# Retiming of the second chunk's x transposes and first-layernorm work, and a new order of Pool's jobs within a place

A Trainium2 kernel in raw Bass, reviewed for correctness before it was run.

## The reference

~~~python
import numpy as np
import jax
import jax.numpy as jnp
def _softmax(x, axis=-1):
    return jax.nn.softmax(x, axis=axis)
def _gelu(x):
    return jax.nn.gelu(x, approximate=True)
def _silu(x):
    return jax.nn.silu(x)
def _sigmoid(x):
    return jax.nn.sigmoid(x)
def _layernorm(x, axis=-1, eps=1e-05):
    m = jnp.mean(x, axis=axis, keepdims=True)
    v = jnp.var(x, axis=axis, keepdims=True)
    return (x - m) / jnp.sqrt(v + eps)
def _scatter_add(tgt, idx, src, axis=0):
    return tgt.at[idx].add(src)
def _segment_sum(src, seg, n):
    return jax.ops.segment_sum(src, seg, n)
kernel_name = 'mk_xattn_ffn_d1_seqx_r8_0ba293'
def setup_inputs(seed: int=0):
    np.random.seed(seed)
    _w = jnp.asarray
    def _rec_inputs():
        import jax
        import jax.numpy as jnp
        _rk = jax.random.key(seed)
        x = -0.000125 + 0.9999 * jax.random.normal(jax.random.fold_in(_rk, 1), (32, 64, 512), jnp.float32)
        _lenS = 64 - jax.random.randint(jax.random.fold_in(_rk, 7), (32,), 0, max(1, 64 // 4) + 1, jnp.int32)
        _lenS2 = 64 - jax.random.randint(jax.random.fold_in(_rk, 8), (32,), 0, max(1, 64 // 4) + 1, jnp.int32)
        _ctx_4096P = jax.random.normal(jax.random.fold_in(_rk, 11), (32, 16, 512), jnp.float32)
        _ctx_4096c = jax.random.dirichlet(jax.random.fold_in(_rk, 511), 0.3 * jnp.ones((16,), jnp.float32), (32, 64))
        _ctx_4096t = jnp.einsum('bsk,bkd->bsd', _ctx_4096c, _ctx_4096P)
        _ctx_4096t = _ctx_4096t * jax.lax.rsqrt(jnp.mean(jnp.square(_ctx_4096t)) + 1e-12) * 0.953939
        ctx_4096 = -1.52775e-05 + 0.999936 * (_ctx_4096t + 0.3 * jax.random.normal(jax.random.fold_in(_rk, 611), (32, 64, 512), jnp.float32))
        return (x, ctx_4096)
    x, ctx_4096 = _rec_inputs()
    def _L0_xattn_setup():
        import jax, jax.numpy as jnp
        import numpy as np
        NUM_HEADS = 8
        def _proj(W, b, x):
            return jnp.einsum('oi,bil->bol', W, x) + b[:, None]
        key = jax.random.key(seed)
        ks = jax.random.split(key, 11)
        B, D, L = (16, 64, 512)
        s = 1.0 / np.sqrt(D).astype(np.float32)
        return {'x_query': jax.random.normal(ks[0], (B, D, L), jnp.float32), 'x_key': jax.random.normal(ks[1], (B, D, L), jnp.float32), 'x_value': jax.random.normal(ks[2], (B, D, L), jnp.float32), 'Wq': jax.random.normal(ks[3], (D, D), jnp.float32) * s, 'bq': jax.random.normal(ks[4], (D,), jnp.float32) * 0.01, 'Wk': jax.random.normal(ks[5], (D, D), jnp.float32) * s, 'bk': jax.random.normal(ks[6], (D,), jnp.float32) * 0.01, 'Wv': jax.random.normal(ks[7], (D, D), jnp.float32) * s, 'bv': jax.random.normal(ks[8], (D,), jnp.float32) * 0.01, 'Wo': jax.random.normal(ks[9], (D, D), jnp.float32) * s, 'bo': jax.random.normal(ks[10], (D,), jnp.float32) * 0.01}
    _L0_xattn_all = _L0_xattn_setup()
    _L0_xattn_in = {k: v for k, v in _L0_xattn_all.items() if k in ('Wq', 'bq', 'Wk', 'bk', 'Wv', 'bv', 'Wo', 'bo')}
    del _L0_xattn_all
    def _L0_ffn_setup():
        import jax, jax.numpy as jnp
        import numpy as np
        GROUP_SIZE = 128
        def dequantize(imatrix, scales, zeros, group_size, out_dtype):
            rs = jnp.repeat(scales, group_size, axis=0)
            rz = jnp.repeat(zeros, group_size, axis=0)
            return ((imatrix.astype(rs.dtype) - rz.astype(rs.dtype)) * rs).astype(out_dtype)
        key = jax.random.key(seed)
        ks = jax.random.split(key, 10)
        H, I, G = (512, 1792, GROUP_SIZE)
        B, S = (4, 256)
        x = jax.random.normal(ks[0], (B, S, H), dtype=jnp.float32)
        gate_w = jax.random.randint(ks[1], (H, I), 0, 16, dtype=jnp.int32)
        gate_z = jax.random.randint(ks[2], (H // G, I), 0, 16, dtype=jnp.int32)
        gate_s = jax.random.uniform(ks[3], (H // G, I), dtype=jnp.float32) * 0.01
        up_w = jax.random.randint(ks[4], (H, I), 0, 16, dtype=jnp.int32)
        up_z = jax.random.randint(ks[5], (H // G, I), 0, 16, dtype=jnp.int32)
        up_s = jax.random.uniform(ks[6], (H // G, I), dtype=jnp.float32) * 0.01
        down_w = jax.random.randint(ks[7], (I, H), 0, 16, dtype=jnp.int32)
        down_z = jax.random.randint(ks[8], (I // G, H), 0, 16, dtype=jnp.int32)
        down_s = jax.random.uniform(ks[9], (I // G, H), dtype=jnp.float32) * 0.01
        return {'x': x, 'gate_w': gate_w, 'gate_z': gate_z, 'gate_s': gate_s, 'up_w': up_w, 'up_z': up_z, 'up_s': up_s, 'down_w': down_w, 'down_z': down_z, 'down_s': down_s}
    _L0_ffn_all = _L0_ffn_setup()
    _L0_ffn_in = {k: v for k, v in _L0_ffn_all.items() if k in ('gate_w', 'gate_z', 'gate_s', 'up_w', 'up_z', 'up_s', 'down_w', 'down_z', 'down_s')}
    del _L0_ffn_all
    return {'x': x, 'ctx_4096': ctx_4096, 'L0_xattn_Wq': _L0_xattn_in['Wq'], 'L0_xattn_bq': _L0_xattn_in['bq'], 'L0_xattn_Wk': _L0_xattn_in['Wk'], 'L0_xattn_bk': _L0_xattn_in['bk'], 'L0_xattn_Wv': _L0_xattn_in['Wv'], 'L0_xattn_bv': _L0_xattn_in['bv'], 'L0_xattn_Wo': _L0_xattn_in['Wo'], 'L0_xattn_bo': _L0_xattn_in['bo'], 'L0_ffn_gate_w': _L0_ffn_in['gate_w'], 'L0_ffn_gate_z': _L0_ffn_in['gate_z'], 'L0_ffn_gate_s': _L0_ffn_in['gate_s'], 'L0_ffn_up_w': _L0_ffn_in['up_w'], 'L0_ffn_up_z': _L0_ffn_in['up_z'], 'L0_ffn_up_s': _L0_ffn_in['up_s'], 'L0_ffn_down_w': _L0_ffn_in['down_w'], 'L0_ffn_down_z': _L0_ffn_in['down_z'], 'L0_ffn_down_s': _L0_ffn_in['down_s']}
def reference(x, ctx_4096, L0_xattn_Wq, L0_xattn_bq, L0_xattn_Wk, L0_xattn_bk, L0_xattn_Wv, L0_xattn_bv, L0_xattn_Wo, L0_xattn_bo, L0_ffn_gate_w, L0_ffn_gate_z, L0_ffn_gate_s, L0_ffn_up_w, L0_ffn_up_z, L0_ffn_up_s, L0_ffn_down_w, L0_ffn_down_z, L0_ffn_down_s):
    import jax
    import jax.numpy as jnp
    def _L0_xattn_ref(x_query, x_key, x_value, Wq, bq, Wk, bk, Wv, bv, Wo, bo):
        import jax, jax.numpy as jnp
        import numpy as np
        NUM_HEADS = 8
        def _proj(W, b, x):
            return jnp.einsum('oi,bil->bol', W, x) + b[:, None]
        B, D, L = x_query.shape
        h = NUM_HEADS
        Lh = L // h
        q = _proj(Wq, bq, x_query)
        k = _proj(Wk, bk, x_key)
        v = _proj(Wv, bv, x_value)
        qh = q.reshape(B, D, h, Lh).transpose(2, 0, 1, 3)
        kh = k.reshape(B, D, h, Lh).transpose(2, 0, 1, 3)
        vh = v.reshape(B, D, h, Lh).transpose(2, 0, 1, 3)
        scale = 1.0 / jnp.sqrt(jnp.asarray(Lh, x_query.dtype))
        scores = jnp.einsum('hbdk,hbek->hbde', qh, kh) * scale
        p = jax.nn.softmax(scores, axis=-1)
        xh = jnp.einsum('hbde,hbek->hbdk', p, vh)
        x = xh.transpose(1, 2, 0, 3).reshape(B, D, L)
        return _proj(Wo, bo, x)
    def _L0_ffn_ref(x, gate_w, gate_z, gate_s, up_w, up_z, up_s, down_w, down_z, down_s):
        import jax, jax.numpy as jnp
        import numpy as np
        GROUP_SIZE = 128
        def dequantize(imatrix, scales, zeros, group_size, out_dtype):
            rs = jnp.repeat(scales, group_size, axis=0)
            rz = jnp.repeat(zeros, group_size, axis=0)
            return ((imatrix.astype(rs.dtype) - rz.astype(rs.dtype)) * rs).astype(out_dtype)
        dt = x.dtype
        gate_proj = dequantize(gate_w, gate_s, gate_z, GROUP_SIZE, dt)
        up_proj = dequantize(up_w, up_s, up_z, GROUP_SIZE, dt)
        down_proj = dequantize(down_w, down_s, down_z, GROUP_SIZE, dt)
        gate = jax.nn.silu(jnp.dot(x, gate_proj))
        up = jnp.dot(x, up_proj)
        return jnp.dot(gate * up, down_proj)
    x = x + _L0_xattn_ref(_layernorm(x, axis=-1), ctx_4096, ctx_4096, L0_xattn_Wq, L0_xattn_bq, L0_xattn_Wk, L0_xattn_bk, L0_xattn_Wv, L0_xattn_bv, L0_xattn_Wo, L0_xattn_bo)
    x = x + _L0_ffn_ref(_layernorm(x, axis=-1), L0_ffn_gate_w, L0_ffn_gate_z, L0_ffn_gate_s, L0_ffn_up_w, L0_ffn_up_z, L0_ffn_up_s, L0_ffn_down_w, L0_ffn_down_z, L0_ffn_down_s)
    return x
_drawn_inputs = setup_inputs
def setup_inputs(seed=0):
    import zlib
    import numpy as np
    out = dict(_drawn_inputs(seed))
    spreads = {}
    factors = {'L0_xattn_bq': 22.105, 'L0_xattn_bk': 8.0, 'L0_xattn_bv': 8.0, 'L0_xattn_bo': 6.107}
    for name, (base, spread) in spreads.items():
        noise = np.random.default_rng([zlib.crc32(name.encode()), seed]).standard_normal(out[name].shape)
        drawn = base * np.exp(spread * noise) if base else spread * noise
        out[name] = jnp.asarray(drawn.astype(out[name].dtype))
    for name, factor in factors.items():
        out[name] = (out[name] * factor).astype(out[name].dtype)
    return out
~~~

## The kernel before

This version passed the check below.

Parts that the change does not touch are left out, as marked.

~~~python
from contextlib import ExitStack
import concourse.bass as bass
from concourse import mybir
F32 = mybir.dt.float32
F32R = mybir.dt.float32r
I32 = mybir.dt.int32
ALU = mybir.AluOpType
ACT = mybir.ActivationFunctionType
AX_X = mybir.AxisListType.X
P = 128
EPS = 1e-5
def xattn_ffn(nc, x, ctx, Wq, bq, Wk, bk, Wv, bv, Wo, bo,
              gate_w, gate_z, gate_s, up_w, up_z, up_s, down_w, down_z, down_s, out):
    B, D, L = x.shape
    Lh = 64
    NC = L // P
    NT = B * D // P
    I = gate_w.shape[1]
    NG = L // P
    NI = I // P
    CT = 4
    NCH = NT // CT
    CR = CT * P
    NS = NCH * NI
    SCALE = 1.0 / Lh ** 0.5
    assert 2 * D == P and L == 512 and CT == NC == NG and NI % 2 == 0 and down_w.shape == (I, L)
    PRE = CT
    def step_at(q):
        n, r = (2 * (q // 8), q % 8) if q % 2 == 0 else (2 * ((q - 3) // 8) + 1, (q - 3) % 8)
        return (n, r // 2) if 0 <= n < NS else None
    def down_at(q):
        return divmod(q - LATE, NC) if 0 <= q - LATE < NC * NS else None
    LATE = 11
    PLACES = 4 * NS + LATE
    PER = 4 * NI
    burst_after = {1: ("SV", PRE)}
    x_after, y_after, ln1_after = {}, {}, {}
    for c in range(NCH - 1):
        q0, t0 = PER * c + (4 if c == 0 else 0), CT * (c + 1)
        for q, kind, j in ((1, "QK", 1), (5, "M", 0), (8, "SV", 1), (12, "QK", 2), (16, "MA", 1), (19, "SV", 2),
                           (23, "QK", 3), (27, "MA", 2), (30, "SV", 3), (34, "QK", 4), (38, "MA", 3), (41, "A", 3),
                           (45, "SV", 4)):
            if t0 + j < NT:
                burst_after[q0 + q] = (kind, t0 + j)
        for j, q in enumerate((22, 33, 44, 48)):
            x_after[q0 + q] = t0 + j
        for j, q in ((1, -4), (2, 6), (3, 15), (4, 26)):
            if t0 + j < NT:
                ln1_after[q0 + q] = t0 + j
    for c in range(1, NCH):
        for i, q in enumerate((18, 29, 37, 40)):
            y_after[PER * c + q] = CT * (c - 1) + i
    qk_after = {q: t for q, (kind, t) in burst_after.items() if kind == "QK"}
    sv_after = {q: t for q, (kind, t) in burst_after.items() if kind == "SV"}
    mix_after = {q: t for q, (kind, t) in burst_after.items() if kind in ("M", "MA")}
    res_after = {q: t - (kind == "MA") for q, (kind, t) in burst_after.items() if kind in ("A", "MA")}
    burst_seq = [burst_after[q] for q in sorted(burst_after)]
    before = {k: p for p, k in zip([("A", PRE - 1)] + burst_seq, burst_seq)}
    ring = [("X", t) for t in range(PRE)]
    for q in range(PLACES):
        if down_at(q):
            n, b = down_at(q)
            ring.append(("D", n, b))
            if n == NS - 1 and b >= 1:
                ring.append(("YB", b - 1))
        if q in x_after:
            ring.append(("X", x_after[q]))
        if q in y_after:
            ring.append(("Y", y_after[q]))
    ring.append(("YB", NC - 1))
    slot = {u: i for i, u in enumerate(ring)}
    wide = slot["D", *down_at(PER * (NCH - 1))]
    wide += (2 - wide) % 4
    pieces = []
    for i in range(NI // 2):
        pieces += [("gu", 0, i), ("gu", 1, i)]
        if i >= 1:
            pieces.append(("d", 0, i - 1))
    pieces.append(("d", 0, NI // 2 - 1))
    piece_at = {p: k for k, p in enumerate(pieces)}
    NP = len(pieces)
    EARLY = 4
    piece_after = {q: EARLY + i for i, q in enumerate((0, 2, 4, 9, 11, 14, 19, 21, 25, 27, 32, 33, 37, 38, 43, 44, 47))}
    half_after = {q + 1: k for q, k in piece_after.items()}
    assert len(piece_after) == NP - EARLY
    def by_vector(k):
        return k >= 8 and k % 2 == 0
    def zeros_at(k):
        return k % 4 if k < 8 else 2 + k % 2
    zeros_so_far = [sum(zeros_at(i) == zeros_at(k) for i in range(k + 1)) for k in range(NP)]
    def zeros_last(k):
        return max((i for i in range(k) if zeros_at(i) == zeros_at(k)), default=None)
    def ready(k):
        v = sum(by_vector(i) for i in range(k + 1))
        return v, k + 1 - v
    with ExitStack() as keep:
        def sem(name):
            return keep.enter_context(nc.semaphore(name))
        def sb(name, shape, dt=F32, stack=keep):
            return stack.enter_context(nc.sbuf_tensor(name, shape, dt))
        x_sb = sb("x_sb", [P, NT, L])
        xT = sb("xT", [P, 2, 2, NG, CR], F32R)
        with ExitStack() as s1:
            wgu_in = sb("wgu_in", [P, 2, NG, I], I32, s1)
            wd_in = sb("wd_in", [P, NI, L], I32, s1)
        wgu = sb("wgu", [P, 2, NG, I], F32R)
        wd = sb("wd", [P, NI, L], F32R)
        with ExitStack() as s2:
            z_in = sb("z_in", [P, 4, 2 * CR], I32, s2)
        yT0 = sb("yT0", [P, NC, CR])
        yT1 = sb("yT1", [P, NC, CR])
        yT = [yT0, yT1]
        with ExitStack() as s3:
            ctx_pre = sb("ctx_pre", [P, PRE, L], F32, s3)
        hr = sb("hr", [P, 2, 2, CR], F32R)
        with ExitStack() as s4:
            sg = sb("sg", [P, 2, NG, NI], F32, s4)
            ab = sb("ab", [P, 2, NG, NI], F32, s4)
            sp_ = sb("sp_", [P, 2, NG, NI], F32, s4)
            fl = sb("fl", [P, 2, NI], F32, s4)
            big = sb("big", [P, 2, NG, NI], I32, s4)
        t_sb = sb("t_sb", [P, 2, CR])
        u_sb = sb("u_sb", [P, CR])
        ctx_sb = sb("ctx_sb", [P, 2, L])
        xn = sb("xn", [P, 2, L])
        xn2 = sb("xn2", [P, 2, L])
        wraw = xn2[0:D, 0, 0:4 * D].rearrange("o (m i) -> o m i", m=4)
        s_raw = xn2[:, 1, 0:2 * P].rearrange("r (a p) -> r a p", a=2)
        qkT = sb("qkT", [P, 2, 2 * NC * D])
        v_sb = sb("v_sb", [P, 2, 2, 4 * Lh])
        e_sb = sb("e_sb", [P, 2, NC, D])
        aT = sb("aT", [P, 2, 4 * D])
        ident = sb("ident", [P, P])
        wT = sb("wT", [P, 4, D])
        warm = sb("warm", [P, 1])
        bqk_in = sb("bqk_in", [P, 2, D])
        bqk = sb("bqk", [P, 2, NC, D])
        bvo = sb("bvo", [P, 2])
        ratio = sb("ratio", [P, 2, NG - 1, NI])
        half_g = sb("half_g", [P, NI])
        last_u = sb("last_u", [P, NI])
        sd = sb("sd", [P, NI, NC])
        st6 = sb("st6", [P, 2, 6])
        mv = sb("mv", [P, 2, NT, 2])
        ve = sb("ve", [P, 2, NT])
        rs = sb("rs", [P, 2, NT])
        nm = sb("nm", [P, 2, NT])
        power = sb("power", [P, 1])
        mx = sb("mx", [P, 2 * NC])
        sm = sb("sm", [P, 2 * NC])
        ri = sb("ri", [P, 2 * NC])
        banks = keep.enter_context(nc.psum_tensor("banks", [P, 8, 512], F32))
        G_BANK, U_BANK, RING_BANK = (0, 2), (1, 3), 4
        s_wsm, s_wsm2, s_bias, s_bx, s_bvo, s_sc, s_id, s_warm = (
            sem(n) for n in ("s_wsm", "s_wsm2", "s_bias", "s_bx", "s_bvo", "s_sc", "s_id", "s_warm"))
        s_x = [sem(f"s_xin{t}") for t in range(NT)]
        s_ctxp = [sem(f"s_ctxp{t}") for t in range(PRE)]
        s_ctx = [sem(f"s_ctx{i}") for i in range(2)]
        s_w = [sem(f"s_w{k}") for k in range(NP)]
        s_zp = [sem(f"s_zp{i}") for i in range(4)]
        s_dif, s_deqa, s_deqv = sem("s_dif"), sem("s_deqa"), sem("s_deqv")
        s_tr, s_wT, s_prep, s_scl = sem("s_tr"), sem("s_wT"), sem("s_prep"), sem("s_scl")
        s_st = [sem(f"s_st{m}") for m in range(2)]
        s_ag = [sem(f"s_ag{m}") for m in range(2)]
        s_ve = [sem(f"s_ve{m}") for m in range(2)]
        s_rs = [sem(f"s_rs{m}") for m in range(2)]
        s_nm = [sem(f"s_nm{m}") for m in range(2)]
        s_xn, s_xnp, s_xn2, s_xn2p, s_pr = (sem(n) for n in ("s_xn", "s_xnp", "s_xn2", "s_xn2p", "s_pr"))
        s_bQK, s_bS, s_bV, s_bM, s_bA = (sem(n) for n in ("s_bQK", "s_bS", "s_bV", "s_bM", "s_bA"))
        s_qk, s_mx, s_sub, s_exp, s_sum, s_ri, s_p = (
            sem(n) for n in ("s_qk", "s_mx", "s_sub", "s_exp", "s_sum", "s_ri", "s_p"))
        s_v, s_aT, s_x1 = sem("s_v"), sem("s_aT"), sem("s_x1")
        s_full, s_free, s_xhi = sem("s_full"), sem("s_free"), sem("s_xhi")
        s_G = [sem(f"s_G{i}") for i in range(2)]
        s_U = [sem(f"s_U{i}") for i in range(2)]
        s_Gs = [sem(f"s_Gs{i}") for i in range(2)]
        s_Us = [sem(f"s_Us{i}") for i in range(2)]
        s_tanh, s_gt, s_uf, s_h, s_hi, s_lo = (
            sem(n) for n in ("s_tanh", "s_gt", "s_uf", "s_h", "s_hi", "s_lo"))
        s_out = sem("s_out")
        def tiles(a):
            return a.rearrange("b d l -> (b d) l").rearrange("(t p) l -> p t l", p=P)
        xf, cf, of = tiles(x), tiles(ctx), tiles(out)
        def ctx_of(t):
            return ctx_pre[:, t, :] if t < PRE else ctx_sb[:, t % 2, :]
        def wait_ctx(eng, t):
            if t < PRE:
                eng.wait_ge(s_ctxp[t], 16)
            else:
                eng.wait_ge(s_ctx[t % 2], 16 * ((t - PRE) // 2 + 1))
        def pair(kind, t):
            if kind == "QK":
                return 0 if t <= PRE else 6
            return 2 if t < PRE and kind == "S" else 6
        def blocks(bank):
            return banks[:, bank, :].rearrange("p (c r) -> p c r", c=NC)
        def unit_bank(u):
            if slot[u] < PRE:
                return RING_BANK
            return RING_BANK + slot[u] % (2 if slot[u] < wide else 4)
        def freed_for(u):
            s = slot[u]
            if s < PRE:
                return s
            return s - 1 if s < wide else min(s - 1, wide) if s < wide + 4 else s - 3
        def piece_of(gu, d, k):
            where, m, i = pieces[k]
            return gu[:, m, :, 2 * i * P:(2 * i + 2) * P] if where == "gu" else d[:, 2 * i:2 * i + 2, :]
        def piece_z(k):
            zt = z_in[:, zeros_at(k), :]
            return zt.rearrange("p (g n) -> p g n", g=NG if pieces[k][0] == "gu" else 2)
        def wait_weights(eng, k):
            v, a = ready(k)
            if v:
                eng.wait_ge(s_deqv, 2 * v)
            eng.wait_ge(s_deqa, a)
        def wait_zeros(eng, k):
            eng.wait_ge(s_zp[zeros_at(k)], 16 * zeros_so_far[k])
        def flat(a):
            return a[:, :, :, :].rearrange("p m g t -> p (m g t)")
        block = keep.enter_context(nc.Block())
        @block.sync
        def _(sync):
            def load_x(t):
                sync.dma_start(x_sb[:, t, :], xf[:, t, :]).then_inc(s_x[t], 16)
            def load_ctx(t):
                if t < PRE:
                    sync.dma_start(ctx_pre[:, t, :], cf[:, t, :]).then_inc(s_ctxp[t], 16)
                    return
                if t >= PRE + 2:
                    sync.wait_ge(s_bV, t - 1)
                sync.dma_start(ctx_sb[:, t % 2, :], cf[:, t, :]).then_inc(s_ctx[t % 2], 16)
            def load_w(k):
                where, m, i = pieces[k]
                if where == "gu":
                    w = (gate_w, up_w)[m][:, 2 * i * P:(2 * i + 2) * P]
                else:
                    w = down_w[2 * i * P:(2 * i + 2) * P, :]
                sync.dma_start(piece_of(wgu_in, wd_in, k), w.rearrange("(g p) n -> p g n", p=P)).then_inc(s_w[k], 16)
            def load_zeros(k):
                where, m, i = pieces[k]
                last = zeros_last(k)
                if last is not None and by_vector(last):
                    sync.wait_ge(s_deqv, 2 * ready(last)[0])
                elif last is not None:
                    sync.wait_ge(s_dif, ready(last)[1])
                if where == "gu":
                    z = (gate_z, up_z)[m][:, 2 * i * P:(2 * i + 2) * P]
                else:
                    z = down_z[2 * i:2 * i + 2, :]
                sync.dma_start(piece_z(k), z.partition_broadcast(P)).then_inc(s_zp[zeros_at(k)], 16)
            CTX_AT = {9: PRE + 2, 11: PRE + 3, 15: PRE + 4, 18: PRE + 5}
            load_x(0)
            load_ctx(0)
            for m, v in enumerate((bq, bk)):
                sync.dma_start(bqk_in[:, m, :],
                               v.rearrange("(a o) -> a o", a=1).partition_broadcast(P)).then_inc(s_bias, 16)
            load_x(1)
            sync.dma_start(s_raw[0:NG * NI, 0, :], gate_s.rearrange("g (t p) -> (g t) p", p=P)).then_inc(s_sc, 16)
            sync.dma_start(s_raw[NG * NI:2 * NG * NI, 0, :],
                           up_s.rearrange("g (t p) -> (g t) p", p=P)).then_inc(s_sc, 16)
            sync.dma_start(s_raw[0:NI * NC, 1, :], down_s.rearrange("g (t p) -> (g t) p", p=P)).then_inc(s_sc, 16)
            load_ctx(1)
            load_x(2)
            load_w(0)
            load_zeros(0)
            load_ctx(2)
            load_x(3)
            load_w(1)
            load_zeros(1)
            load_ctx(3)
            load_x(PRE)
            load_ctx(PRE)
            for k in range(2, NP):
                load_w(k)
                if k == 3:
                    load_x(PRE + 1)
                    load_ctx(PRE + 1)
                if k in CTX_AT:
                    load_ctx(CTX_AT[k])
                load_zeros(k)
                if 4 <= k < 4 + NT - PRE - 2:
                    load_x(PRE - 2 + k)
            for c in range(1, NCH):
                for t in range(CT * c + 6, min(CT * c + 10, NT)):
                    load_ctx(t)
                for t in range(CT * (c - 1), CT * c):
                    sync.wait_ge(s_free, slot["Y", t] + 1)
                    sync.dma_start(of[:, t, :], x_sb[:, t, :]).then_inc(s_out, 16)
            for b in range(NC):
                sync.wait_ge(s_free, slot["YB", b] + 1)
                cols = slice(b * P, (b + 1) * P)
                sync.dma_start(of[:, NT - CT:, cols], x_sb[:, NT - CT:, cols]).then_inc(s_out, 16)
            sync.wait_ge(s_out, 16 * NT)
        @block.gpsimd
        def _(pool):
            pool.memset(ident[:, :], 0.0).then_inc(s_id, 1)
            pool.wait_ge(s_id, 1)
            pool.affine_select(out=ident[:, :], in_=ident[:, :], compare_op=ALU.not_equal, fill=1.0,
                               base=0, pattern=[[-1, P]], channel_multiplier=1).then_inc(s_id, 1)
            pool.memset(power[:, :], -0.5).then_inc(s_id, 1)
            for h in range(2):
                for m, v in enumerate((bv, bo)):
                    pool.dma_start(bvo[h * D:(h + 1) * D, m:m + 1],
                                   v.rearrange("(o a) -> o a", a=1)).then_inc(s_bvo, 16)
            pool.wait_ge(s_id, 3)
            def rstd(m, t):
                pool.wait_ge(s_ve[m], t + 1)
                pool.tensor_tensor(rs[:, m, t:t + 1], ve[:, m, t:t + 1], power[:, :], ALU.pow).then_inc(s_rs[m], 1)
            def weigh(t):
                pool.wait_ge(s_ri, t + 1)
                e = e_sb[:, :, :, :].rearrange("p h c e -> p (h c) e")
                pool.tensor_tensor(e, e, ri[:, :].unsqueeze(2).to_broadcast([P, 2 * NC, D]), ALU.mult).then_inc(s_p, 1)
            def norm1(t):
                pool.wait_ge(s_nm[0], t + 1)
                pool.wait_ge(s_bQK, t - 1)
                pool.tensor_scalar(xn[:, t % 2, :], x_sb[:, t, :], rs[:, 0, t:t + 1], nm[:, 0, t:t + 1],
                                   ALU.mult, ALU.add).then_inc(s_xnp, 1)
            def norm2(t):
                pool.wait_ge(s_nm[1], t + 1)
                pool.wait_ge(s_full, slot["X", t - 2] + 1)
                pool.tensor_scalar(xn2[:, t % 2, :], x_sb[:, t, :], rs[:, 1, t:t + 1], nm[:, 1, t:t + 1],
                                   ALU.mult, ALU.add).then_inc(s_xn2p, 1)
            def less_zeros(k):
                pool.wait_ge(s_w[k], 16)
                wait_zeros(pool, k)
                pool.tensor_tensor(piece_of(wgu_in, wd_in, k), piece_of(wgu_in, wd_in, k), piece_z(k),
                                   ALU.subtract).then_inc(s_dif, 1)
            def product(n):
                h = t_sb[:, n % 2, :]
                pool.wait_ge(s_gt, n + 1)
                pool.wait_ge(s_uf, n + 1)
                pool.tensor_tensor(h, h, u_sb[:, :], ALU.mult).then_inc(s_h, 1)
            def high(n):
                pool.wait_ge(s_h, n + 1)
                if n >= 2:
                    pool.wait_ge(s_full, slot["D", n - 2, NC - 1] + 1)
                else:
                    pool.wait_ge(s_bV, PRE)
                pool.tensor_copy(hr[:, n % 2, 0, :], t_sb[:, n % 2, :]).then_inc(s_hi, 1)
            def low(n):
                pool.wait_ge(s_hi, n + 1)
                pool.tensor_tensor(hr[:, n % 2, 1, :], t_sb[:, n % 2, :], hr[:, n % 2, 0, :].bitcast(F32),
                                   ALU.subtract).then_inc(s_lo, 1)
            rstd(0, 0)
            rstd(0, 1)
            pool.wait_ge(s_bias, 32)
            pool.tensor_copy(bqk[:, :, :, :], bqk_in[:, :, :].unsqueeze(2).to_broadcast([P, 2, NC, D])).then_inc(s_bx, 1)
            rstd(0, 2)
            for j in range(PRE):
                weigh(j)
                if j >= 1:
                    rstd(1, j - 1)
                if j + 3 <= PRE:
                    rstd(0, j + 3)
                if j < PRE - 1:
                    less_zeros(j)
            rstd(1, PRE - 1)
            less_zeros(PRE - 1)
            for q in range(PLACES):
                at = step_at(q)
                if at and at[1] == NG - 1:
                    product(at[0])
                    if at[0] < NS - 1:
                        high(at[0])
                    low(at[0])
                if q - 4 in sv_after:
                    weigh(sv_after[q - 4])
                if q - 1 in res_after:
                    rstd(1, res_after[q - 1])
                if q - 3 in res_after:
                    norm2(res_after[q - 3])
                if q in ln1_after:
                    rstd(0, ln1_after[q])
                if q - 2 in ln1_after:
                    norm1(ln1_after[q - 2])
                if q in piece_after and not by_vector(piece_after[q]):
                    less_zeros(piece_after[q])
        @block.scalar
        def _(act):
            def load(s, dst, src):
                act.dma_start(dst, src).then_inc(s, 16)
            act.wait_ge(s_warm, 1)
            act.activation(warm[:, :], warm[:, :], ACT.Exp)
            load(s_wsm, wraw[:, 0, :], Wq)
            load(s_wsm, wraw[:, 1, :], Wk)
            load(s_wsm2, wraw[:, 2, :], Wv)
            load(s_wsm2, wraw[:, 3, :], Wo)
            def normalise(dst, m, t):
                act.wait_ge(s_nm[m], t + 1)
                return act.activation(dst, x_sb[:, t, :], ACT.Identity, bias=nm[:, m, t:t + 1],
                                      scale=rs[:, m, t:t + 1])
            def norm1(t):
                if t >= 2:
                    act.wait_ge(s_bQK, t - 1)
                normalise(xn[:, t % 2, :], 0, t).then_inc(s_xn, 1)
            def norm2(t):
                if t < 2:
                    act.wait_ge(s_tr, t + 2)
                else:
                    act.wait_ge(s_full, slot["X", t - 2] + 1)
                normalise(xn2[:, t % 2, :], 1, t).then_inc(s_xn2, 1)
            def take_v(t):
                act.wait_ge(s_bV, t + 1)
                if t >= PRE:
                    act.wait_ge(s_bS, t + 1)
                if t >= 2:
                    act.wait_ge(s_bA, t - 1)
                act.activation(v_sb[:, t % 2, :, :], banks[:, 6:8, 256:512], ACT.Identity,
                               bias=bvo[:, 0:1]).then_inc(s_v, 1)
            def power_of(t):
                act.wait_ge(s_sub, t + 1)
                act.activation(e_sb[:, :, :, :], e_sb[:, :, :, :], ACT.Exp, scale=SCALE).then_inc(s_exp, 1)
            def take_a(t):
                act.wait_ge(s_bM, t + 1)
                if t >= 1:
                    act.wait_ge(s_bA, t)
                if t >= PRE:
                    act.wait_ge(s_x1, t)
                act.copy(aT[:, :, :], banks[:, 6:8, 0:256]).then_inc(s_aT, 1)
            def take_x(t):
                act.wait_ge(s_full, slot["X", t] + 1)
                c = t // CT
                if c >= 2:
                    act.wait_ge(s_U[1], 2 * NI * (c - 1))
                cols = slice(t % CT * P, (t % CT + 1) * P)
                act.copy(xT[:, c % 2, 0, :, cols], blocks(unit_bank(("X", t)))).then_inc(s_xhi, 1)
            def convert(k):
                act.wait_ge(s_dif, ready(k)[1])
                act.copy(piece_of(wgu, wd, k), piece_of(wgu_in, wd_in, k)).then_inc(s_deqa, 1)
            def rescale(n, g):
                it = n % NI
                for bank, full, done, m in ((G_BANK[n % 2], s_G, s_Gs, 0), (U_BANK[n % 2], s_U, s_Us, 1)):
                    act.wait_ge(full[n % 2], NG * (n // 2) + g + 1)
                    act.activation(banks[:, bank, :], banks[:, bank, :], ACT.Copy,
                                   scale=ratio[:, m, g, it:it + 1]).then_inc(done[n % 2], 1)
            def gate(n):
                it = n % NI
                act.wait_ge(s_G[n % 2], NG * (n // 2 + 1))
                if n >= 2:
                    act.wait_ge(s_lo, n - 1)
                act.activation(t_sb[:, n % 2, :], banks[:, G_BANK[n % 2], :], ACT.Tanh,
                               scale=half_g[:, it:it + 1]).then_inc(s_tanh, 1)
            def take_u(n):
                it = n % NI
                act.wait_ge(s_U[n % 2], NG * (n // 2 + 1))
                if n >= 1:
                    act.wait_ge(s_h, n)
                act.activation(u_sb[:, :], banks[:, U_BANK[n % 2], :], ACT.Copy,
                               scale=last_u[:, it:it + 1]).then_inc(s_uf, 1)
            def high(n):
                act.wait_ge(s_h, n + 1)
                act.wait_ge(s_full, slot["D", n - 2, NC - 1] + 1)
                act.copy(hr[:, n % 2, 0, :], t_sb[:, n % 2, :]).then_inc(s_hi, 1)
            norm1(0)
            norm1(1)
            act.wait_ge(s_bvo, 64)
            for j in range(PRE):
                power_of(j)
                if j + 2 <= PRE:
                    norm1(j + 2)
                take_v(j)
                if j >= 2:
                    take_x(j - 2)
                if j >= 1:
                    convert(j - 1)
                take_a(j)
                if j >= 1:
                    norm2(j - 1)
            take_x(PRE - 2)
            norm2(PRE - 1)
            take_x(PRE - 1)
            convert(PRE - 1)
            act.wait_ge(s_prep, 1)
            for q in range(PLACES):
                at = step_at(q)
                if at and at[1] < NG - 1:
                    rescale(*at)
                elif at:
                    gate(at[0])
                    take_u(at[0])
                    if at[0] == NS - 1:
                        high(at[0])
                if q in sv_after:
                    take_v(sv_after[q])
                if q - 3 in sv_after:
                    power_of(sv_after[q - 3])
                if q - 1 in mix_after:
                    take_a(mix_after[q - 1])
                if q in x_after:
                    take_x(x_after[q])
                if q - 4 in piece_after and not by_vector(piece_after[q - 4]):
                    convert(piece_after[q - 4])
        @block.tensor
        def _(pe):
            HALVES = [slice(i * D, (i + 1) * D) for i in range(2)]
            TURNS = [(0, 0), (0, 1), (1, 0), (1, 1)]
            def project(t):
                at = pair("QK", t)
                wait_ctx(pe, t)
                if t <= PRE:
                    pe.wait_ge(s_xn, t + 1)
                else:
                    pe.wait_ge(s_xnp, t - PRE)
                for m, src in enumerate((xn[:, t % 2, :], ctx_of(t))):
                    for c in range(NC):
                        for b, hp in TURNS:
                            r, k = HALVES[b], HALVES[hp]
                            h = 2 * c + hp
                            mm = pe.matmul(banks[k, at + b, (m * NC + c) * D:(m * NC + c + 1) * D],
                                           src[r, h * Lh:(h + 1) * Lh], wT[r, m, :], start=True, stop=True)
                mm.then_inc(s_bQK, 1)
            def score(t):
                at = pair("S", t)
                pe.wait_ge(s_qk, 2 * (t + 1))
                for c in range(NC):
                    for hp, b in TURNS:
                        r, o = HALVES[hp], HALVES[b]
                        mm = pe.matmul(banks[o, at + hp, c * D:(c + 1) * D], qkT[r, b, c * D:(c + 1) * D],
                                       qkT[r, b, (NC + c) * D:(NC + c + 1) * D], start=True, stop=True)
                mm.then_inc(s_bS, 1)
            def values(t):
                wait_ctx(pe, t)
                for b, g in TURNS:
                    r, o = HALVES[b], HALVES[g]
                    mm = pe.matmul(banks[o, 6 + b, 256:512], wT[r, 2, :], ctx_of(t)[r, g * 256:(g + 1) * 256],
                                   start=True, stop=True)
                mm.then_inc(s_bV, 1)
            def mix(t):
                pe.wait_ge(s_p, t + 1)
                for j in range(NC):
                    for b, g in TURNS:
                        r, o = HALVES[b], HALVES[g]
                        h = NC * g + j
                        mm = pe.matmul(banks[o, 6 + b, j * D:(j + 1) * D], e_sb[r, h % 2, h // 2, :], wT[r, 3, :],
                                       start=True, stop=True)
                mm.then_inc(s_bM, 1)
            def apply(t):
                at = pair("A", t)
                pe.wait_ge(s_aT, t + 1)
                pe.wait_ge(s_v, t + 1)
                for j in range(NC):
                    for g, b in TURNS:
                        r, o = HALVES[g], HALVES[b]
                        mm = pe.matmul(banks[o, at + g, 256 + j * Lh:256 + (j + 1) * Lh],
                                       aT[r, b, j * D:(j + 1) * D], v_sb[r, t % 2, b, j * Lh:(j + 1) * Lh],
                                       start=True, stop=True)
                mm.then_inc(s_bA, 1)
            def free_slot(u):
                if freed_for(u) > 0:
                    pe.wait_ge(s_free, freed_for(u))
                if slot[u] == wide:
                    pe.wait_ge(s_x1, NT)
                return banks[:, unit_bank(u), :]
            def turn_x(t):
                bank = free_slot(("X", t))
                if t < PRE:
                    pe.wait_ge(s_xn2, t + 1)
                else:
                    pe.wait_ge(s_xn2p, t - PRE + 1)
                for g in range(NG):
                    mm = pe.transpose(bank[:, g * P:(g + 1) * P], xn2[:, t % 2, g * P:(g + 1) * P], ident[:, :])
                mm.then_inc(s_full, 1)
            def turn_y(t):
                c, i = divmod(t, CT)
                bank = free_slot(("Y", t))
                pe.wait_ge(s_free, slot["D", NI * (c + 1) - 1, NC - 1] + 1)
                for b in range(NC):
                    mm = pe.transpose(bank[:, b * P:(b + 1) * P], yT[c % 2][:, b, i * P:(i + 1) * P], ident[:, :])
                mm.then_inc(s_full, 1)
            def turn_last(b):
# ... lines 572 to 609 left out
            def wait_burst(kind, t):
# ... lines 611 to 615 left out
                elif kind == "A":
                    pe.wait_ge(s_x1, t + 1)
                else:
                    pe.wait_ge(s_aT, t + 1)
            pe.wait_ge(s_id, 2)
# ... lines 621 to 639 left out
            for j in range(PRE):
# ... lines 641 to 646 left out
                if j == 0:
                    pe.wait_ge(s_wT, 2)
                else:
                    pe.wait_ge(s_x1, j)
                values(j)
# ... lines 652 to 661 left out
            for q in range(PLACES):
# ... lines 663 to 673 left out
                if q in burst_after:
# ... lines 675 to 681 left out
                    elif kind == "A":
                        apply(t)
                    else:
                        if kind == "MA":
                            apply(t - 1)
# ... lines 687 to 689 left out
        def _(dve):
            def stats(m, t):
                if m == 0:
                    dve.wait_ge(s_x[t], 16)
                else:
                    dve.wait_ge(s_x1, t + 1)
                dve.bn_stats(st6[:, m, :], x_sb[:, t, :]).then_inc(s_st[m], 1)
# ... lines 697 to 747 left out
            def less_zeros(k, half):
                dve.wait_ge(s_w[k], 16)
                wait_zeros(dve, k)
                n = (NG if pieces[k][0] == "gu" else 2) // 2
                g = slice(half * n, (half + 1) * n)
                dve.tensor_tensor(piece_of(wgu, wd, k)[:, g, :], piece_of(wgu_in, wd_in, k)[:, g, :],
# ... lines 754 to 784 left out
            def take_down(n, b):
# ... lines 786 to 790 left out
                if it == 0:
                    if c <= 1 and b == 0:
                        wait_weights(dve, NP - 1 if c else 5)
                    dve.tensor_scalar(y, bank, sd[:, it, b:b + 1], None, ALU.mult).then_inc(s_free, 1)
                    return
# ... lines 796 to 822 left out
            for j in range(PRE):
# ... lines 824 to 830 left out
                if j == 0:
                    divide()
                    dve.wait_ge(s_bvo, 64)
                else:
                    residual(j - 1)
                invert(j)
# ... lines 837 to 851 left out
            for q in range(PLACES):
# ... lines 853 to 866 left out
                if q - 2 in qk_after:
                    take_qk(qk_after[q - 2], 1)
                if q - 1 in sv_after:
                    most(sv_after[q - 1])
                if q - 2 in sv_after:
                    less_max(sv_after[q - 2])
                if q - 4 in sv_after:
                    invert(sv_after[q - 4])
                if q in res_after:
                    residual(res_after[q])
                if q - 1 in res_after:
                    stats(1, res_after[q - 1])
                if q - 2 in res_after:
                    shift(1, res_after[q - 2])
                if q in ln1_after:
                    stats(0, ln1_after[q])
                if q - 1 in ln1_after:
                    shift(0, ln1_after[q - 1])
                if q in piece_after and by_vector(piece_after[q]):
                    less_zeros(piece_after[q], 0)
# ... lines 887 to 889 left out
_INS = ["x", "ctx_4096", "L0_xattn_Wq", "L0_xattn_bq", "L0_xattn_Wk", "L0_xattn_bk", "L0_xattn_Wv", "L0_xattn_bv",
        "L0_xattn_Wo", "L0_xattn_bo", "L0_ffn_gate_w", "L0_ffn_gate_z", "L0_ffn_gate_s", "L0_ffn_up_w",
        "L0_ffn_up_z", "L0_ffn_up_s", "L0_ffn_down_w", "L0_ffn_down_z", "L0_ffn_down_s"]
def kernel(**inputs):
# ... lines 894 to 898 left out
    for name in _INS:
        a = np.ascontiguousarray(inputs[name])
        arrays[f"in_{name}"] = a
        args.append(nc.dram_tensor(f"in_{name}", a.shape, mybir.dt.from_np(a.dtype), kind="ExternalInput").ap())
    out = nc.dram_tensor("out", arrays["in_x"].shape, F32, kind="ExternalOutput").ap()
# ... lines 904 to 906 left out
~~~

## The change

The change retunes the hand-written schedule that runs attention bursts for the next chunk underneath the FFN steps. In the first chunk's period the x transposes of tiles 4 and 5 move later, and the first layernorm of each period's leading tile starts two places earlier so that its projection never waits. On the Pool engine the normalisations and the softmax weighting now come ahead of the FFN product and its high/low split, so that the attention chain is served first.

~~~diff
--- before.py
+++ after.py
@@ -41,11 +41,11 @@
                            (23, "QK", 3), (27, "MA", 2), (30, "SV", 3), (34, "QK", 4), (38, "MA", 3), (41, "A", 3),
                            (45, "SV", 4)):
             if t0 + j < NT:
                 burst_after[q0 + q] = (kind, t0 + j)
-        for j, q in enumerate((22, 33, 44, 48)):
+        for j, q in enumerate((29, 40, 44, 48) if c == 0 else (22, 33, 44, 48)):
             x_after[q0 + q] = t0 + j
-        for j, q in ((1, -4), (2, 6), (3, 15), (4, 26)):
+        for j, q in ((1, -6), (2, 6), (3, 15), (4, 26)):
             if t0 + j < NT:
                 ln1_after[q0 + q] = t0 + j
     for c in range(1, NCH):
         for i, q in enumerate((18, 29, 37, 40)):
@@ -358,23 +358,23 @@
             rstd(1, PRE - 1)
             less_zeros(PRE - 1)
             for q in range(PLACES):
                 at = step_at(q)
+                if q - 3 in res_after:
+                    norm2(res_after[q - 3])
+                if q - 2 in ln1_after:
+                    norm1(ln1_after[q - 2])
+                if q - 4 in sv_after:
+                    weigh(sv_after[q - 4])
                 if at and at[1] == NG - 1:
                     product(at[0])
                     if at[0] < NS - 1:
                         high(at[0])
                     low(at[0])
-                if q - 4 in sv_after:
-                    weigh(sv_after[q - 4])
                 if q - 1 in res_after:
                     rstd(1, res_after[q - 1])
-                if q - 3 in res_after:
-                    norm2(res_after[q - 3])
                 if q in ln1_after:
                     rstd(0, ln1_after[q])
-                if q - 2 in ln1_after:
-                    norm1(ln1_after[q - 2])
                 if q in piece_after and not by_vector(piece_after[q]):
                     less_zeros(piece_after[q])
         @block.scalar
         def _(act):
~~~

## The check

The check is the build for the chip, then a run in the instruction-level simulator with its race detector on. The run must end, and the outputs must be finite and agree with the reference within bounds. The ways it can end:

A. it passes
B. a data race: two accesses to the same memory (SBUF, PSUM or DRAM) that nothing orders, a PSUM bank conflict among them
C. a semaphore race: a wait that different increments can meet, or an increment or clear that is not ordered with a wait and can change what the wait sees
D. deadlock or hang: instructions wait on each other for ever, whether the build finds the cycle, the simulator stops, or the run times out
E. NaN or inf turns up in an output or on the way
F. wrong values: finite, but they differ from the reference by more than the check allows
G. a read of memory that was never written or still holds another tile's data, or an access out of bounds
H. the build refuses the kernel: no space, an operand or instruction that the hardware rules do not allow, or a check of the builder such as low-precision accumulation
I. the chip stops the program with an error

## The review, before the run

Constants: NT = 16, NCH = 4, NI = 14, NS = 56, PER = 56, PLACES = 4·56 + 11 = 235, PRE = 4.

**x_after.** For c = 0, q0 = 4, so X4..X7 now fall at places 33, 44, 48, 52.
- Residuals for tiles 4..7 are at 20, 31, 42, 45, so Pool's `norm2` calls are at 23, 34, 45, 48, each before its transpose.
- `norm2(6)` at 45 waits for X4 (place 33) and `norm2(7)` at 48 waits for X5 (place 44). Both are earlier, so the two `xn2` slots are safe.
- X7 stays at 52, ahead of step 14 at place 56.

**Ring.** `slot`, `unit_bank` and `freed_for` all derive from the same `ring` list. The moves stay before place 168, so `wide` keeps its value, and banks 4/5 do not meet the burst banks 6/7.

**Pool reordering.** `weigh`, `norm1` and `norm2` now precede `product`/`high`/`low` in a place.
- `weigh` waits on `s_ri`, made by DVE's `invert` at the same place. `norm2` waits on `s_nm[1]` from the place before.
- Down projections trail by `LATE = 11`, so none of these needs the product issued after it.
- Each of `s_p`, `s_xnp`, `s_xn2p`, `s_h`, `s_hi` and `s_lo` keeps its own order of increments. No new unordered access appears.

**ln1_after: least trust.** The entry `(1, -6)` is stored at `ln1_after[q0 + q]`.
- For c = 1 and c = 2 it gives places 50 and 106, which are legal.
- For c = 0, q0 = 4, so the key is **-2**, for tile t0 + 1 = 5. It used to be 0.

The consumers all sit in `for q in range(PLACES)`, which starts at 0:
- DVE `if q in ln1_after: stats(0, ...)` needs q = -2 and never runs for tile 5.
- Pool `if q in ln1_after: rstd(0, ...)` needs q = -2 and never runs.
- DVE `if q - 1 in ln1_after: shift(0, ...)` needs q = -1 and never runs.
- Pool `if q - 2 in ln1_after: norm1(...)` needs q = 0 and **does** run.

The prologue does not fill the gap. Pool's prologue is fully visible and calls `rstd(0, 0)` through `rstd(0, 4)` only (`if j + 3 <= PRE`). The earlier version handled tile 5 at place 0 in the loop, so a hidden DVE prologue that passed with it would not also do tile 5.

At place 0 Pool therefore enters `norm1(5)` and executes `pool.wait_ge(s_nm[0], t + 1)`, that is 6. Tiles 0..4 have raised `s_nm[0]` to 5.

The next raise could only come from `shift(0, 6)` at DVE place 11. That needs Pool's `rstd(0, 6)` at place 10, behind the blocked wait. `rstd(0, 6)` would itself ask `s_ve[0]` for 7 with tile 5 missing.

The other engines then stop:
- PE has `("QK", 5)` after place 5. `project(5)` waits `pe.wait_ge(s_xnp, t - PRE)` = 1, and `norm1(5)` is the first increment.
- DVE's `take_qk(5)` follows that projection, so DVE does not reach place 10.
- ACT's `convert(4)` at place 4 waits for `s_dif` = 5, but Pool's `less_zeros(4)` comes later in place 0.
- Sync's zero loads for piece 8 wait for `s_dif` = 7.

No engine can release another, and nothing asserts that the keys are non-negative.

**Races, NaN, build.** The prologue is unchanged, and the few places run before the stop use unchanged orderings. Tile 5 is not normalised with unwritten `rs`/`nm`, because the wait blocks first. Shapes, dtypes and allocations are untouched.

Chances: A 2%, B 1%, C 1%, D 94%, E 0.5%, F 0.5%, G 0.5%, H 0.5%, I 0%.

Forecast: D

## The result

The version deadlocked.

~~~text
DeadlockException: Deadlock detected!
simulate(): machine quiescent with 53 timeline(s) still parked — deadlock:
  core 0 I-245: parked on SemWait { wait: SyncWait { sync_type: semaphore, id: 170, ant_name: Some("s_nm0"), wait_mode: sem_ge_imm, wait_value: Some(6), wait_reg: None }, receive_overhead_ns: 8 }
  core 0 I-2628: parked on DeviceAcquire { device: Engine { engine: PE, component: WAIT_STAGE }, role: OTHER, parts: DeviceParts { mask: 65535, mode: 0 } }
  core 0 I-2628: parked on SemWait { wait: SyncWait { sync_type: semaphore, id: 173, ant_name: Some("s_xnp"), wait_mode: sem_ge_imm, wait_value: Some(1), wait_reg: None }, receive_overhead_ns: 29 }
  core 0 I-2629: parked on DeviceAcquire { device: Engine { engine: PE, component: WAIT_STAGE }, role: OTHER, parts: DeviceParts { mask: 65535, mode: 0 } }
  core 0 I-2630: parked on DeviceAcquire { device: Engine { engine: PE, component: WAIT_STAGE }, role: OTHER, parts: DeviceParts { mask: 65535, mode: 0 } }
  core 0 I-2631: parked on DeviceAcquire { device: Engine { engine: PE, component: WAIT_STAGE }, role: OTHER, parts: DeviceParts { mask: 65535, mode: 0 } }
  core 0 I-2632: parked on DeviceAcquire { device: Engine { engine: PE, component: WAIT_STAGE }, role: OTHER, parts: DeviceParts { mask: 65535, mode: 0 } }
  core 0 I-2633: parked on DeviceAcquire { device: Engine { engine: PE, component: WAIT_STAGE }, role: OTHER, parts: DeviceParts { mask: 65535, mode: 0 } }
  core 0 I-2634: parked on DeviceAcquire { device: Engine { engine: PE, component: WAIT_STAGE }, role: OTHER, parts: DeviceParts { mask: 65535, mode: 0 } }
  core 0 I-2635: parked on DeviceAcquire { device: Engine { engine: PE, component: WAIT_STAGE }, role: OTHER, parts: DeviceParts { mask: 65535, mode: 0 } }
  core 0 I-2636: parked on DeviceAcquire { device: Engine { engine: PE, component: ISSUE_QUEUE }, role: OTHER, parts: DeviceParts { mask: 65535, mode: 0 } }
  core 0 I-6137: parked on SemWait { wait: SyncWait { sync_type: semaphore, id: 203, ant_name: Some("s_tanh"), wait_mode: sem_ge_imm, wait_value: Some(1), wait_reg: None }, receive_overhead_ns: 7 }
  core 0 I-6139: parked on DeviceAcquire { device: Engine { engine: DVE, component: WAIT_STAGE }, role: OTHER, parts: DeviceParts { mask: 65535, mode: 0 } }
  core 0 I-959: parked on SemWait { wait: SyncWait { sync_type: semaphore, id: 155, ant_name: Some("s_dif"), wait_mode: sem_ge_imm, wait_value: Some(5), wait_reg: None }, receive_overhead_ns: 8 }
[cut]
~~~

## The repair

A later version passed the same check. Against the failing version:

~~~diff
--- before.py
+++ after.py
@@ -38,19 +38,19 @@
     for c in range(NCH - 1):
         q0, t0 = PER * c + (4 if c == 0 else 0), CT * (c + 1)
         for q, kind, j in ((1, "QK", 1), (5, "M", 0), (8, "SV", 1), (12, "QK", 2), (16, "MA", 1), (19, "SV", 2),
                            (23, "QK", 3), (27, "MA", 2), (30, "SV", 3), (34, "QK", 4), (38, "MA", 3), (41, "A", 3),
                            (45, "SV", 4)):
             if t0 + j < NT:
                 burst_after[q0 + q] = (kind, t0 + j)
         for j, q in enumerate((29, 40, 44, 48) if c == 0 else (22, 33, 44, 48)):
             x_after[q0 + q] = t0 + j
-        for j, q in ((1, -6), (2, 6), (3, 15), (4, 26)):
+        for j, q in ((1, -6 if c else -4), (2, 6), (3, 15), (4, 26)):
             if t0 + j < NT:
                 ln1_after[q0 + q] = t0 + j
     for c in range(1, NCH):
         for i, q in enumerate((18, 29, 37, 40)):
             y_after[PER * c + q] = CT * (c - 1) + i
     qk_after = {q: t for q, (kind, t) in burst_after.items() if kind == "QK"}
     sv_after = {q: t for q, (kind, t) in burst_after.items() if kind == "SV"}
     mix_after = {q: t for q, (kind, t) in burst_after.items() if kind in ("M", "MA")}
     res_after = {q: t - (kind == "MA") for q, (kind, t) in burst_after.items() if kind in ("A", "MA")}
~~~

## Why

**The fault.** The changed line is `for j, q in ((1, -6), (2, 6), (3, 15), (4, 26)):`. The key stored is `q0 + q`, and `q0` is 4 for c = 0 but 56 and 112 for c = 1 and 2. The first entry, for tile 5, therefore moves from key 0 to key -2. The other two keys are 50 and 106, which are legal.

Layernorm 1 of tile 5 and later is emitted by four tests at three offsets in loops that run `for q in range(PLACES)`. With key -2 they fire as follows:

- `if q in ln1_after:` for `stats(0, 5)` on DVE and `rstd(0, 5)` on Pool needs q = -2, so neither is emitted.
- `if q - 1 in ln1_after:` for `shift(0, 5)` on DVE needs q = -1, so it is not emitted.
- `if q - 2 in ln1_after:` for `norm1(5)` on Pool needs q = 0, so it is emitted.

The consumer survives and its producers are gone.

**Order of events.**

1. In Pool's code, `norm1(5)` stands at the head of place 0, before `less_zeros(4)` at the end of that place. It executes `pool.wait_ge(s_nm[0], t + 1)`, which is 6. This is I-245, parked on `s_nm0` at 6. The next possible raise is `shift(0, 6)` at DVE place 11.
2. PE reaches `project(5)` at place 5 and waits `pe.wait_ge(s_xnp, t - PRE)`, which is 1. Only Pool's parked `norm1(5)` could make the first increment. This is I-2628.
3. ACT's `convert(4)` at place 4 waits for `s_dif` at `ready(4)[1]`, which is 5. The prologue gave four increments, and the fifth is Pool's `less_zeros(4)`, behind the parked wait. This is I-959.
4. `gate(0)` is at place 6, since `step_at(6)` is (0, 3). It follows `convert(4)` in ACT's code and is the first increment of `s_tanh`. I-6137 is parked on `s_tanh` at 1. A DVE instruction, I-6139, is held at that engine's wait stage, so the waiter is most likely DVE. With DVE stopped there, place 11 is out of reach.

The value of `s_nm0` can be pinned. ACT passed its prologue `norm1(4)`, which waits for 5, before reaching `convert(4)`. Pool is still waiting for 6. The count is therefore 5, and tile 5's increment is the one missing.

The root is a missing increment. Even a DVE that reached `shift(0, 6)` would depend on Pool's `rstd(0, 6)` at place 10, behind the parked wait.

**The repair.** `(1, -6 if c else -4)` puts the key for c = 0 back at 0. `stats` and `rstd` for tile 5 fall at place 0, `shift` at place 1, and `norm1` at place 2, three places before `project(5)`. This is a cure: the missing instructions are emitted again, and no wait was weakened. The earlier start stays for c = 1 and 2.

The later `x_after` places and the new Pool order remain in the version that passed, so neither causes the hang. In the old Pool order `norm1` also preceded `less_zeros`, so key -2 should hang there too (not run).

**Not settled.** DVE's prologue, the body of `shift` and the line holding the `s_tanh` wait are left out, and the report is cut. That `shift` raises `s_nm` and needs `rs` is inferred from the visible users of both. Except for I-2628, which the report also shows at PE's wait stage, the engine of each semaphore wait is inferred.

## On a chip

It would hang on a chip too, because tile 5's increment of `s_nm[0]` is absent from the program and the next one, from `shift(0, 6)`, depends on Pool work behind the parked wait, so Pool's wait can never be met. This rests on the code; the Trainium skill, in "Debugging Trainium Hangs", lists unsatisfiable semaphore waits as a kernel-level cause of hangs.

## The review in hindsight

The review was right on letter and cause. The deciding step was putting c = 0 into the key: "For c = 0, q0 = 4, so the key is **-2**, for tile t0 + 1 = 5." It then tested each consumer at its own offset and found that only `norm1` still fires. It also closed the other way out by counting Pool's prologue `rstd` calls up to tile 4. It named the waits on `s_nm[0]` at 6, `s_xnp` at 1 and `s_dif` at 5, all three of which the tool printed.

One link was not the one reported. The review said "DVE's `take_qk(5)` follows that projection, so DVE does not reach place 10." The tool shows a wait on `s_tanh` at 1, most likely DVE's, instead. The visible code held half of that chain: ACT's `gate(0)` at place 6 sits behind `convert(4)` at place 4. The line with the `s_tanh` wait is left out, so the exact stop could not be read there. The conclusion that DVE stops before tile 6's shift stands.

## What to carry to other kernels

When a schedule is a table of places and several engines read it at different offsets, evaluate every changed key for the first period as well as the steady state. A key below the loop's start silently drops the jobs at small offsets, while a job at a larger offset may still be emitted and wait for them. Check that each producer and each consumer of a tile is emitted as many times as the schedule intends; an assertion that no key is negative would have stopped this build (not run).
